# A change to a kernel

A Trainium2 kernel in raw Bass. Each change is traced through the code before it is run; then its result is given, and at the end why.

## The inputs

From the reference program:

~~~python
kernel_name = 'mk_conv_preact_d2_conv_nhwc1024_r4_ba72b6'
~~~

The reference program's inputs, by name, type and shape:

~~~text
x: float32 [8, 16, 16, 256]
L0_conv_w_qkv0: float32 [256, 768]
L0_conv_w_out0: float32 [256, 256]
L0_conv_w_qkv1: float32 [256, 768]
L0_conv_w_out1: float32 [256, 256]
L1_conv_Wq: float32 [256, 256]
L1_conv_bq: float32 [256]
L1_conv_Wk: float32 [256, 256]
L1_conv_bk: float32 [256]
L1_conv_Wv: float32 [256, 256]
L1_conv_bv: float32 [256]
L1_conv_Wo: float32 [256, 256]
L1_conv_bo: float32 [256]
L1_conv_sigma: float32 [1]
~~~

## The kernel

This version passes the check below. Parts that the changes do not touch are left out, as marked.

~~~python
import concourse.bass as bass
from concourse import mybir
from contextlib import ExitStack
FP32 = mybir.dt.float32
FP32R = mybir.dt.float32r
INT32 = mybir.dt.int32
ALU = mybir.AluOpType
ACT = mybir.ActivationFunctionType
AX = mybir.AxisListType
BATCHES, SIDE, DIM = 8, 16, 256
TOKENS = SIDE * SIDE
P = 128
TT = TOKENS // P
CC = DIM // P
# ... lines 15 to 17 left out
QUAD = 32
QUADS = P // QUAD
# ... lines 20 to 29 left out
GROUPS = TOKENS // QUAD
TURN = 2 * FOUR + QUAD
AHEAD, AGAIN = "ahead", "again"
ONLY_X, ONLY_X1, BOTH = slice(0, 1), slice(1, 2), slice(0, 2)
def tile_of(n):
    return 1 - n // TT, n % TT
def build(nc, x, w_qkv0, w_out0, w_qkv1, w_out1, wq, bq, wk, bk, wv, bv, wo, bo, sigma, out):
    with ExitStack() as ctx:
# ... lines 38 to 73 left out
        ident = sb("ident", [P, P])
# ... lines 75 to 83 left out
        x_blocks = sb("x_blocks", [P, CC, GROUPS, QUAD])
# ... lines 85 to 125 left out
        y_out = sb("y_out", [P, CC, GROUPS, QUAD])
        bias_col = sb("bias_col", [P, CC])
        move_gate = sb("move_gate", [P, 1])
        near_banks = [ctx.enter_context(nc.psum_tensor(f"bank{i}", [P, 512], FP32)) for i in range(2)]
        tiled = ctx.enter_context(nc.psum_tensor("tiled", [P, 2, 2, 512], FP32))
        far_banks = [ctx.enter_context(nc.psum_tensor(f"bank{i}", [P, 512], FP32)) for i in (6, 7)]
        bank = near_banks + [tiled[:, axis, half, :] for axis in range(2) for half in range(2)] + far_banks
        first_bank, stat_bank = [bank[0], bank[3]], bank[1]
        proj_bank, q_bank, y_bank = [bank[1], bank[0], bank[6], bank[3]], [bank[4], bank[5]], bank[2]
        t_bank, vp_banks, s_bank, at_bank, pv_bank = bank[1], [bank[0], bank[6]], bank[7], bank[7], bank[7]
        fold_bank, column_bank = bank[7], bank[6]
        last_y_bank, last_row_bank = [bank[2], bank[4]], bank[3]
        last_t_bank, last_vp_banks = [bank[0], bank[2]], [bank[6], bank[7]]
        last_s_bank, last_at_bank, last_pv_bank = [bank[3], bank[0]], [bank[2], bank[6]], [bank[7], bank[3]]
        t_last, at_last, y_last, x1b_last = x_in, q[:, 0, :, :], q[:, 1, :, :], k_v[:, 0, 0, :, :]
        vp_last = x_blocks[:, :, :, :].rearrange("p c g a -> p c (g a)")
        xt_first = attn
        x_loaded, x_half_loaded, stored = sem("x_loaded"), sem("x_half_loaded"), sem("stored")
        w_loaded = [sem(f"w_loaded{i}") for i in range(2)]
        qk_loaded, first_half_ready = sem("qk_loaded"), sem("first_half_ready")
        wout_loaded, l1_loaded, bias_loaded = sem("wout_loaded"), sem("l1_loaded"), sem("bias_loaded")
        iota_done, const_step, consts_ready = sem("iota_done"), sem("const_step"), sem("consts_ready")
        blank_ready = sem("blank_ready")
        head_ready = sem("head_ready")
        w_hi_done, w_split = sem("w_hi_done"), sem("w_split")
        fold_ready, fold_hi_done, fold_split = sem("fold_ready"), sem("fold_hi_done"), sem("fold_split")
        wot_ready, wot_done, bias_step = sem("wot_ready"), sem("wot_done"), sem("bias_step")
        r_split = sem("r_split")
        xt_ready, x_flipped, x_moved, y_flipped = sem("xt_ready"), sem("x_flipped"), sem("x_moved"), sem("y_flipped")
        blocks_loaded, last_row_ready = sem("blocks_loaded"), sem("last_row_ready")
        norm_step, stat_in, stat_sum = sem("norm_step"), sem("stat_in"), sem("stat_sum")
        var_ready, rstd_ready, coef_ready = sem("var_ready"), sem("rstd_ready"), sem("coef_ready")
        xn_ready = [sem(f"xn_ready{k}") for k in range(2)]
        xn_hi_done = [sem(f"xn_hi_done{k}") for k in range(2)]
        xn_split = [sem(f"xn_split{k}") for k in range(2)]
        turned = sem("turned")
        kv_proj, kv_taken = sem("kv_proj"), sem("kv_taken")
        v_cleared, v_placed = sem("v_cleared"), [sem(f"v_placed{axis}") for axis in range(2)]
        q_proj, q_taken = sem("q_proj"), sem("q_taken")
        pe_waited = sem("pe_waited")
        kv_ready, o_ready = sem("kv_ready"), sem("o_ready")
        kv_masked, kv_masked_act = sem("kv_masked"), sem("kv_masked_act")
        o_flipped = sem("o_flipped")
        o_hi_done, o_lo_done = sem("o_hi_done"), sem("o_lo_done")
        y_ready, x1_ready, x1b_ready = sem("y_ready"), sem("x1_ready"), sem("x1b_ready")
        t_ready, t_hi_done, t_lo_done = sem("t_ready"), sem("t_hi_done"), sem("t_lo_done")
        row_done = sem("row_done")
        vp_ready, vp_hi_done, vp_lo_done = sem("vp_ready"), sem("vp_hi_done"), sem("vp_lo_done")
        s_ready, logits_done, max_ready = sem("s_ready"), sem("logits_done"), sem("max_ready")
        exp_done, sums_inverted = sem("exp_done"), sem("sums_inverted")
        soft_step, attn_ready = sem("soft_step"), sem("attn_ready")
        at_ready, at_hi_done, at_lo_done = sem("at_ready"), sem("at_hi_done"), sem("at_lo_done")
        pv_ready, out_ready = sem("pv_ready"), sem("out_ready")
        last_o_taken = sem("last_o_taken")
        x1_half, last_norm, last_hi, last_split = sem("x1_half"), sem("last_norm"), sem("last_hi"), sem("last_split")
        last_t_ready, last_t_taken, last_v_taken = sem("last_t_ready"), sem("last_t_taken"), sem("last_v_taken")
        last_logits, last_max, last_exp, last_inverse = sem("last_logits"), sem("last_max"), sem("last_exp"), sem("last_inverse")
        last_scaled, last_weights_ready = sem("last_scaled"), sem("last_weights_ready")
        last_at_ready, last_at_taken, last_pv_ready, last_y_ready = (sem("last_at_ready"), sem("last_at_taken"),
                                                                     sem("last_pv_ready"), sem("last_y_ready"))
        x_dram = x.rearrange("b h w d -> b (h w) d")
# ... lines 187 to 199 stand in the diff
            def store_y(b):
                sp.wait_ge(y_flipped, b + 2)
                for g in range(QUADS):
                    sp.dma_start(blocks_of(out_dram, b)[g], y_out[g * QUAD:(g + 1) * QUAD, :, :, :]).then_inc(stored, 16)
            sp.dma_start(x_in[:, 0, :], x_dram[0, 0:P, :]).then_inc(x_loaded, 16)
            sp.dma_start(wl1[:, 0, :, :], wq.rearrange("(c p) n -> p c n", p=P)).then_inc(qk_loaded, 16)
            for axis, w in ((1, w_qkv1), (0, w_qkv0)):
                sp.dma_start(wqkv_in[:, axis, 0, :], w[0:P, :]).then_inc(w_loaded[axis], 16)
            sp.dma_start(wl1[:, 2, :, :], wo.rearrange("(c p) n -> p c n", p=P)).then_inc(l1_loaded, 16)
            for i, vector in enumerate((bq, bv)):
                sp.dma_start(bias_in[:, i, :], vector.rearrange("(c p) -> p c", p=P), allow_slow_non_contiguous=True).then_inc(bias_loaded, 16)
            sp.dma_start(wk_in[:, :, DIM], bk.rearrange("(c p) -> p c", p=P), allow_slow_non_contiguous=True).then_inc(bias_loaded, 16)
            sp.dma_start(sig[:, :], sigma.rearrange("(a n) -> a n", a=1).partition_broadcast(P)).then_inc(bias_loaded, 16)
            load_x(0)
            sp.dma_start(bo_row[:, :], bo.rearrange("(a n) -> a n", a=1).partition_broadcast(P)).then_inc(bias_loaded, 16)
            for axis, w in ((1, w_out1), (0, w_out0)):
                for j in range(QUADS):
                    four = j if axis == 0 else j ^ 1
                    sp.dma_start(wout_in[j * QUAD:(j + 1) * QUAD, axis, :, :],
                                 w[four * FOUR:(four + 1) * FOUR, :].rearrange("(a p) n -> p a n", a=2)).then_inc(wout_loaded, 16)
            def place_v(b, axis, sequences=range(SEQS)):
                sp.wait_ge(kv_taken, TILES * b + TT * (2 - axis))
                for s in sequences:
                    tokens = slice(s * SIDE, (s + 1) * SIDE)
                    sp.dma_start(v_wide[tokens, axis, :, s % NEAR, :], k_v[tokens, axis, :, 1, :]).then_inc(v_placed[axis], 16)
            def next_x(b, source):
                sp.wait_ge(x_flipped, b)
                load_x(source)
            def batch(b, has_two, x_ahead):
                place_v(b + 1, 1)
                place_v(b + 1, 0)
                if has_two:
                    store_y(b - 2)
                if x_ahead:
                    next_x(b + 3, LAST if x_ahead == AGAIN else b + 3)
            next_x(1, 1)
            sp.wait_ge(v_cleared, 1)
            place_v(0, 1, range(NEAR, SEQS))
            sp.wait_ge(v_cleared, 2)
            place_v(0, 0, range(SEQS - FEW))
            next_x(2, 2)
            batch(0, False, AHEAD)
            batch(1, False, AHEAD)
            with sp.Fori(2, BATCHES - 3) as b:
                batch(b, True, AHEAD)
# ... lines 245 to 254 stand in the diff
            pool.iota(iota_row[:, :], [[0, 1]], base=0, channel_multiplier=1).then_inc(iota_done, 1)
            for i, pattern in ((0, [[1, 256]]), (3, [[1, 32], [0, 8]]), (1, [[1, 16], [0, 16]]), (2, [[0, 16], [1, 16]])):
                pool.iota(iota_j[:, i, :], pattern, base=0, channel_multiplier=0).then_inc(iota_done, 1)
            def turn(b):
                if not (isinstance(b, int) and b == 0):
                    pool.wait_ge(q_proj, 2 * b)
                pool.wait_ge(xn_hi_done[0], b)
                pool.tensor_tensor(xn_lo[0][:, :, :], xn[0][:, :, :], xn_hi[0][:, :, :].bitcast(FP32), ALU.subtract).then_inc(xn_split[0], 1)
                for c in range(CC):
                    pool.tensor_tensor(xt_lo[:, c, :].rearrange("p (w h) -> p w h", w=SIDE), by_axis(xn[0][:, c, :], 0),
                                       by_axis(xn_hi[0][:, c, :].bitcast(FP32), 0), ALU.subtract)
                for c in range(CC):
                    last = pool.tensor_copy(xt_hi[:, c, :].rearrange("p (w h) -> p w h", w=SIDE), by_axis(xn_hi[0][:, c, :], 0))
                last.then_inc(turned, 1)
            def inverse_root(n, ks):
                pool.wait_ge(var_ready, n + 1)
                pool.tensor_tensor(rstd[:, ks, :], var_eps[:, ks, :], minus_half[:, ks, :], ALU.pow).then_inc(rstd_ready, 1)
            pool.memset(minus_half[:, :, :], -0.5).then_inc(iota_done, 1)
            def clear(axis):
                for t in range(TT):
                    for n in range(0, NEAR, 2):
                        last = pool.memset(v_wide[:, axis, t, n:n + 2, :], 0.0)
                last.then_inc(v_cleared, 1)
            pool.wait_ge(consts_ready, 1)
            clear(1)
            pool.wait_ge(iota_done, 6)
            inverse_root(0, ONLY_X)
            clear(0)
            def batch(b, has_prev):
                turn(b + 1)
                if has_prev:
                    add_bias(b - 1)
                    weights(b - 1)
                else:
                    pool.wait_ge(bias_step, 6)
                pool.wait_ge(x_flipped, b + 3)
                pool.wait_ge(x1_ready, b + 1)
                pool.tensor_tensor(move_gate[:, :], minus_half[:, 0, 0:1], minus_half[:, 0, 0:1], ALU.add)
                pool.tensor_copy(res[0][:, :, :], res[1][:, :, :]).then_inc(x_moved, 1)
                pool.wait_ge(x_moved, 2 * b + 1)
                pool.tensor_tensor(move_gate[:, :], minus_half[:, 0, 0:1], minus_half[:, 0, 0:1], ALU.add)
# ... lines 296 to 318 left out
            inverse_root(LAST + 2, ONLY_X1)
        @block.scalar
        def _(act):
# ... lines 322 to 355 left out
            def split_o(b, axis):
                act.wait_ge(o_flipped, 4 * b + 4 - axis)
                for p in range(CC):
                    last = act.activation(by_axis(o_hi[:, axis, p, :], axis), flipped(axis, p), ACT.Copy)
                last.then_inc(o_hi_done, 1)
# ... lines 361 to 374 left out
            def high_values(b, t):
                act.wait_ge(vp_ready, TT * b + t + 1)
                act.activation(vp_hi[:, t, :], vp_banks[t][:, 0:DIM], ACT.Copy).then_inc(vp_hi_done, 1)
            def batch(b, has_prev):
# ... lines 379 to 383 left out
                split_o(b, 1)
                split_o(b, 0)
# ... lines 386 to 417 left out
            def high_out():
                act.wait_ge(wout_loaded, 2 * QUADS * 16)
# ... lines 420 to 440 left out
                tokens = slice(s * SIDE, (s + 1) * SIDE)
                act.dma_start(v_wide[tokens, 0, :, s % NEAR, :], k_v[tokens, 0, :, 1, :]).then_inc(v_placed[0], 16)
            act.wait_ge(consts_ready, 2)
            take_q(0, 0, DIM ** -0.5)
            take_q(0, 1, DIM ** -0.5)
            normalise(0, 1)
            mask_kv(0)
            high_out()
            batch(0, False)
            with act.Fori(1, LAST) as b:
                batch(b, True)
            mask_kv(LAST)
            high_t(LAST - 1)
            high_values(LAST - 1, 0)
            high_values(LAST - 1, 1)
            split_o(LAST, 1)
            act.wait_ge(o_flipped, 4 * BATCHES)
            act.activation(by_axis(o_last[:, 0, :], 0), flipped(0, 0), ACT.Copy).then_inc(last_o_taken, 1)
            exponentials(LAST - 1, 0)
            exponentials(LAST - 1, 1)
            act.wait_ge(sums_inverted, LAST)
            for t in range(TT):
                last = act.activation(attn[:, t, :], exp_col[:, t, :], ACT.Copy, scale=inv_sum[:, 1, t:t + 1])
            last.then_inc(soft_step, 1)
            act.wait_ge(coef_ready, LAST + 3)
            act.wait_ge(xn_split[1], LAST)
            act.activation(xn[1][:, 0, :], x1[:, 0, :], ACT.Identity, bias=nbias[:, 1, 0:1], scale=rstd[:, 1, 0:1]
                           ).then_inc(last_norm, 1)
            act.wait_ge(last_norm, 1)
            act.activation(xn_hi[1][:, 0, :], xn[1][:, 0, :], ACT.Copy).then_inc(last_hi, 1)
            split_attn(LAST - 1, bank[4])
            act.wait_ge(last_t_ready, 1)
            act.activation(t_last[:, 0, :], last_t_bank[0][:, 0:TOKENS], ACT.Identity, bias=c1[:, 0:1]).then_inc(last_t_taken, 1)
            for t in range(TT):
                act.wait_ge(vp_ready, TT * LAST + t + 1)
                act.activation(vp_last[:, t, :], last_vp_banks[t][:, 0:DIM], ACT.Copy).then_inc(last_v_taken, 1)
            for t in range(TT):
                act.wait_ge(last_max, t + 1)
                act.activation(exp_row[:, t, :], log_row[:, t, :], ACT.Exp, bias=neg_max[:, 0, t:t + 1], accum_out=exp_sum[:, 0, t:t + 1])
                act.activation(exp_col[:, t, :], log_col[:, t, :], ACT.Exp, bias=neg_max[:, 1, t:t + 1], accum_out=exp_sum[:, 1, t:t + 1]
                               ).then_inc(last_exp, 1)
# ... lines 482 to 487 stand in the diff
            def const(inst):
                inst.then_inc(const_step, 1)
                steps[0] += 1
                dve.wait_ge(const_step, steps[0])
            dve.memset(scratch[:, 1, 0:P], 0.0).then_inc(blank_ready, 1)
            for c in range(CC):
                dve.memset(y_turned[:, c, 0:P], 0.0).then_inc(stored, STORE)
            dve.memset(y_turned[:, :, P:TOKENS], 0.0).then_inc(out_ready, 1)
            dve.wait_ge(iota_done, 1)
            for i, (shift_by, keep) in enumerate(((0, 0x7f), (4, 0x7f), (0, 15), (3, 0x7f))):
                dve.tensor_scalar(part_i[:, i:i + 1], iota_row[:, :], shift_by, keep, ALU.logical_shift_right, ALU.bitwise_and)
            const(dve.tensor_scalar(head_i[:, :], iota_row[:, :], 4, 3, ALU.logical_shift_right, ALU.bitwise_and))
            dve.tensor_copy(pi[:, :], part_i[:, :])
            dve.wait_ge(iota_done, 3)
            dve.tensor_copy(ji[:, 0, :], iota_j[:, 0, :])
            const(dve.tensor_copy(ji[:, 3, :], iota_j[:, 3, :]))
            dve.tensor_scalar(ident[:, :], ji[:, 0, 0:P], pi[:, 0:1], None, ALU.is_equal)
            dve.tensor_scalar(group_avg[:, :], ji[:, 3, 0:P], pi[:, 3:4], 1.0 / GROUP, ALU.is_equal, ALU.mult).then_inc(consts_ready, 1)
            def flip_x(b, dst):
                dve.wait_ge(blocks_loaded, STORE * (b + 1))
                if dst is x_new and not (isinstance(b, int) and b == 2):
                    dve.wait_ge(x_moved, 2 * (b - 2))
                dve.transpose(dst[:, :, :].rearrange("p c n -> p (c n)"), x_blocks[:, :, :, :].rearrange("p c g a -> p (c g a)")
                              ).then_inc(x_flipped, 1)
            def flip_y(b):
                dve.wait_ge(out_ready, b + 2)
                dve.wait_ge(stored, STORE * (b + 2))
                dve.transpose(y_out[:, :, :, :].rearrange("p c g a -> p (c g a)"), y_turned[:, :, :].rearrange("p c n -> p (c n)")
                              ).then_inc(y_flipped, 1)
            def moments_of(k, src):
                for c in range(CC):
                    last = dve.bn_stats(moments[:, k, c, :], src[c])
                return last
            def statistics(n, ks, last):
                last.then_inc(norm_step, 1)
                dve.wait_ge(norm_step, 4 * n + 1)
                dve.memset(gate[:, :], 0.0)
                for k in range(ks.start, ks.stop):
                    for c in range(CC):
                        last = dve.bn_aggr(mv[:, k, c, :], moments[:, k, c, :])
                last.then_inc(stat_in, 1)
            def spread(n, ks):
                cols = slice(ks.start * CC, ks.stop * CC)
                dve.wait_ge(stat_sum, 2 * n + 1)
                dve.tensor_copy(gmean[:, ks, :].rearrange("p k c -> p (k c)"), stat_bank[:, cols]).then_inc(norm_step, 1)
                dve.wait_ge(norm_step, 4 * n + 2)
                dve.tensor_tensor(shift[:, 0, ks, :], mv[:, ks, :, 0], gmean[:, ks, :], ALU.subtract).then_inc(norm_step, 1)
                dve.wait_ge(norm_step, 4 * n + 3)
                dve.tensor_tensor(shift[:, 1, ks, :], shift[:, 0, ks, :], shift[:, 0, ks, :], ALU.mult).then_inc(norm_step, 1)
                dve.wait_ge(norm_step, 4 * n + 4)
                dve.tensor_tensor(shift[:, 0, ks, :], shift[:, 1, ks, :], mv[:, ks, :, 1], ALU.add).then_inc(stat_in, 1)
# ... lines 539 to 562 left out
            def flip_o(axis, t):
                dve.transpose(o_turned[:, axis, t * QUADS:(t + 1) * QUADS, 0:2 * FOUR],
                              tiled[:, axis, t, :].rearrange("p (g k) -> p g k", k=2 * FOUR)).then_inc(o_flipped, 1)
            def flip_outputs(b):
                dve.wait_ge(o_ready, TT * b + 1)
                flip_o(1, 0)
                flip_o(0, 0)
                dve.wait_ge(o_ready, TT * b + 2)
                flip_o(1, 1)
                flip_o(0, 1)
            def flipped(axis, p):
                return o_turned[:, axis, :, :].rearrange("p g k -> p (g k)").rearrange("p (s k) -> p s k", s=SIDE)[:, :, p * PAIR:p * PAIR + SIDE]
            def split_o(b, axis):
                dve.wait_ge(o_hi_done, 2 * b + 2 - axis)
                for p in range(CC):
                    last = dve.tensor_tensor(by_axis(o_lo[:, axis, p, :], axis), flipped(axis, p),
                                             by_axis(o_hi[:, axis, p, :].bitcast(FP32), axis), ALU.subtract)
                last.then_inc(o_lo_done, 1)
            def logits(b, t):
                dve.wait_ge(row_done, TT * (b + 1))
                dve.wait_ge(s_ready, TT * (b + 1))
                dve.scalar_tensor_tensor(log_row[:, t, :], s_bank[:, t * TOKENS + t * P:t * TOKENS + (t + 1) * P],
                                         row_term[:, t:t + 1], row_mask[:, :], ALU.add, ALU.add)
                dve.scalar_tensor_tensor(log_col[:, t, :], s_bank[:, t * TOKENS:(t + 1) * TOKENS],
                                         row_term[:, t:t + 1], col_mask[:, t, :], ALU.add, ALU.add).then_inc(logits_done, 1)
            def maxima(b):
                dve.wait_ge(logits_done, TT * (b + 1))
                dve.tensor_reduce(neg_max[:, 0, :], log_row[:, :, :], AX.X, ALU.max, negate=True)
                dve.tensor_reduce(neg_max[:, 1, :], log_col[:, :, :], AX.X, ALU.max, negate=True).then_inc(max_ready, 1)
            def split_attn(b, src=at_bank):
                dve.wait_ge(at_hi_done, b + 1)
                dve.tensor_tensor(at_lo[:, :, :, :].rearrange("p j i q -> p (j i q)"), src[:, :],
                                  at_hi[:, :, :, :].rearrange("p j i q -> p (j i q)").bitcast(FP32), ALU.subtract).then_inc(at_lo_done, 1)
            def final_sum(b, src=pv_bank):
                dve.wait_ge(pv_ready, b + 1)
                dve.wait_ge(x1b_ready, b + 1)
                dve.tensor_tensor(y_turned[:, :, :].rearrange("p c n -> p (c n)"), src[:, :],
                                  x1b[:, :, :].rearrange("p c n -> p (c n)"), ALU.add).then_inc(out_ready, 1)
            def invert_sums(b):
                dve.wait_ge(exp_done, TT * (b + 1))
                dve.reciprocal(inv_sum[:, :, :], exp_sum[:, :, :]).then_inc(sums_inverted, 1)
            def low_t(b):
                dve.wait_ge(t_hi_done, b + 1)
                for c in range(CC):
                    last = dve.scalar_tensor_tensor(t_lo[:, c, :], t_bank[:, c * TOKENS:(c + 1) * TOKENS], c1[:, c:c + 1],
# ... lines 608 to 615 stand in the diff
                if has_prev:
                    split_x(b + 1)
                    low_t(b - 1)
                    low_values(b - 1, 0)
                    low_values(b - 1, 1)
                flip_outputs(b)
                if has_prev:
                    logits(b - 1, 0)
                    logits(b - 1, 1)
                else:
                    low_out()
                split_o(b, 1)
                if has_prev:
                    maxima(b - 1)
                split_o(b, 0)
                if has_prev:
                    flip_y(b - 2)
                flip_x(b + 2, x_new)
                if has_prev:
                    invert_sums(b - 1)
                else:
                    make_mask(2)
                dve.wait_ge(x_flipped, b + 3)
                moments_of(0, [x_new[:, c, :] for c in range(CC)])
                dve.wait_ge(y_ready, b + 1)
                dve.wait_ge(x1b_ready, b)
                if has_prev:
                    dve.wait_ge(x_moved, 2 * b)
                dve.tensor_tensor(x1[:, :, :].rearrange("p c n -> p (c n)"), y_bank[:, :],
                                  res[0][:, :, :].rearrange("p c n -> p (c n)"), ALU.add).then_inc(x1_ready, 1)
                dve.wait_ge(x1_ready, b + 1)
                statistics(b + 2, BOTH, moments_of(1, [x1[:, c, :] for c in range(CC)]))
                spread(b + 2, BOTH)
                if has_prev:
                    split_attn(b - 1)
                variance(b + 2, BOTH)
                coefficients(b + 2, BOTH)
                split_x1(b)
                if not has_prev:
                    low_values_weights()
                mask_kv(b + 1)
# ... lines 657 to 675 left out
            def take_columns():
                dve.wait_ge(fold_ready, 2)
                dve.tensor_copy(s0[:, :], column_bank[:, DIM:DIM + 1]).then_inc(bias_step, 1)
                const(dve.tensor_tensor(scratch[:, :, 0:P], column_bank[:, 0:DIM].rearrange("p (c n) -> p c n", c=CC),
                                        ident[:, :].unsqueeze(1).broadcast_to([P, CC, P]), ALU.mult))
                const(dve.tensor_reduce(c1[:, :], scratch[:, :, 0:P], AX.X, ALU.add))
                const(dve.tensor_tensor(scratch[:, :, 0:P], fold_bank[:, DIM:2 * DIM].rearrange("p (c n) -> p c n", c=CC),
                                        ident[:, :].unsqueeze(1).broadcast_to([P, CC, P]), ALU.mult))
                dve.tensor_reduce(r_col[:, :], scratch[:, :, 0:P], AX.X, ALU.add).then_inc(bias_step, 1)
                const(dve.tensor_tensor(bias_out[:, :], fold_bank[:, 0:DIM], bo_row[:, :], ALU.add))
                const(dve.tensor_tensor(scratch[:, :, 0:P], bias_out[:, :].rearrange("p (c n) -> p c n", c=CC),
                                        ident[:, :].unsqueeze(1).broadcast_to([P, CC, P]), ALU.mult))
# ... lines 688 to 705 left out
            spread(0, ONLY_X)
# ... lines 707 to 715 left out
                              ALU.mult, ALU.add).then_inc(first_half_ready, 1)
            dve.wait_ge(first_half_ready, 1)
            dve.wait_ge(xn_ready[0], 1)
            for c in (1, 0):
                last = dve.tensor_copy(xt_first[:, c, :].rearrange("p (w h) -> p w h", w=SIDE), by_axis(xn[0][:, c, :], 0))
            last.then_inc(turned, 1)
            flip_x(0, res[0])
            low_qkv(1)
            low_qkv(0)
            low_g()
            dve.wait_ge(bias_loaded, 5 * 16)
            dve.memset(scratch[:, 0, 0:P], 1.0).then_inc(bias_step, 1)
            dve.wait_ge(bias_step, 1)
            for c in range(CC):
                dve.tensor_scalar(bk_rep[:, c, :], scratch[:, 0, 0:P], wk_in[:, c, DIM:DIM + 1], None, ALU.mult)
                dve.tensor_scalar(bq_rep[:, c, :], scratch[:, 0, 0:P], bias_in[:, 0, c:c + 1], None, ALU.mult)
                last = dve.tensor_scalar(bv2_rep[:, c, :], scratch[:, 0, 0:P], bias_in[:, 1, c:c + 1], 2.0, ALU.mult, ALU.mult)
            last.then_inc(bias_step, 1)
            dve.wait_ge(bias_step, 2)
            const(dve.tensor_tensor(neg_gw[:, :], sig[:, :], sig[:, :], ALU.mult))
            const(dve.tensor_scalar(neg_gw[:, :], neg_gw[:, :], -2.0, None, ALU.mult))
            dve.reciprocal(neg_gw[:, :], neg_gw[:, :])
            for t in range(TT):
                last = dve.tensor_scalar(hcol[:, t:t + 1], pi[:, 1:2], float(t * SIDE // TT), None, ALU.add)
            const(last)
            masks = [(row_mask[:, :], P, 2, pi[:, 2:3], 1, pi[:, 1:2])]
            masks += [(col_mask[:, t, :], TOKENS, 1, hcol[:, t:t + 1], 2, pi[:, 2:3]) for t in range(TT)]
            make_mask(0)
            take_wo()
            make_mask(1)
            flip_x(1, res[1])
            dve.wait_ge(x_flipped, 2)
            statistics(1, ONLY_X, moments_of(0, [res[1][:, c, :] for c in range(CC)]))
            spread(1, ONLY_X)
            variance(1, ONLY_X)
            coefficients(1, ONLY_X)
            mask_kv(0)
            split_x(1)
            take_columns()
            batch(0, False)
# ... lines 756 to 771 stand in the diff
                dve.wait_ge(y_ready, LAST + c + 1)
                dve.tensor_tensor(x1[:, c, :], last_y_bank[c][:, 0:TOKENS], res[0][:, c, :], ALU.add).then_inc(done, 1)
# ... lines 774 to 781 stand in the diff
                own = attn[:, t, t * P:(t + 1) * P]
                last = dve.scalar_tensor_tensor(own, exp_row[:, t, :], inv_sum[:, 0, t:t + 1], own, ALU.mult, ALU.add)
            last.then_inc(attn_ready, 1)
            coefficients(LAST + 2, ONLY_X1)
            dve.wait_ge(coef_ready, LAST + 3)
            dve.tensor_scalar(xn[1][:, 1, :], x1[:, 1, :], rstd[:, 1, 1:2], nbias[:, 1, 1:2],
                              ALU.mult, ALU.add).then_inc(last_split, 1)
            dve.wait_ge(last_split, 1)
            dve.tensor_copy(xn_hi[1][:, 1, :], xn[1][:, 1, :]).then_inc(last_split, 1)
            dve.wait_ge(last_split, 2)
            dve.tensor_tensor(xn_lo[1][:, 1, :], xn[1][:, 1, :], xn_hi[1][:, 1, :].bitcast(FP32), ALU.subtract).then_inc(last_split, 1)
            dve.wait_ge(last_hi, 1)
            dve.tensor_tensor(xn_lo[1][:, 0, :], xn[1][:, 0, :], xn_hi[1][:, 0, :].bitcast(FP32), ALU.subtract).then_inc(last_split, 1)
            split_attn(LAST - 1, bank[4])
            dve.wait_ge(last_row_ready, 1)
            dve.tensor_tensor(x1b_last[:, :, :], last_row_bank[:, :].rearrange("p (t d) -> p t d", t=TT),
# ... lines 798 to 805 stand in the diff
                dve.scalar_tensor_tensor(log_row[:, t, :], last_s_bank[t][:, t * P:(t + 1) * P], row_term[:, t:t + 1], row_mask[:, :],
                                         ALU.add, ALU.add).then_inc(last_logits, 1)
                dve.scalar_tensor_tensor(log_col[:, t, :], last_s_bank[t][:, 0:TOKENS], row_term[:, t:t + 1], col_mask[:, t, :],
                                         ALU.add, ALU.add).then_inc(last_logits, 1)
                dve.wait_ge(last_logits, 2 * t + 1)
                dve.tensor_reduce(neg_max[:, 0, t:t + 1], log_row[:, t, :], AX.X, ALU.max, negate=True)
                dve.wait_ge(last_logits, 2 * t + 2)
                dve.tensor_reduce(neg_max[:, 1, t:t + 1], log_col[:, t, :], AX.X, ALU.max, negate=True).then_inc(last_max, 1)
            for t in range(TT):
                dve.wait_ge(last_exp, t + 1)
                dve.reciprocal(inv_sum[:, :, t], exp_sum[:, :, t]).then_inc(last_inverse, 1)
                dve.wait_ge(last_inverse, t + 1)
                dve.tensor_scalar(attn[:, t, :], exp_col[:, t, :], inv_sum[:, 1, t:t + 1], None, ALU.mult).then_inc(last_scaled, 1)
                dve.wait_ge(last_scaled, t + 1)
                own = attn[:, t, t * P:(t + 1) * P]
                dve.scalar_tensor_tensor(own, exp_row[:, t, :], inv_sum[:, 0, t:t + 1], own, ALU.mult, ALU.add).then_inc(last_weights_ready, 1)
            final_sum(LAST - 1, bank[5])
            flip_y(LAST - 1)
            dve.wait_ge(x1b_ready, BATCHES)
            for t in range(TT):
                dve.wait_ge(last_pv_ready, t + 1)
                dve.tensor_tensor(y_last[:, t, :], last_pv_bank[t][:, 0:DIM], x1b_last[:, t, :], ALU.add).then_inc(last_y_ready, 1)
        @block.tensor
        def _(pe):
            def product(dst, pairs, first=True, final=True):
                passes = [(a, b) for (a_hi, a_lo), (b_hi, b_lo) in pairs
                          for a, b in ((a_hi, b_hi), (a_hi, b_lo), (a_lo, b_hi))]
                for i, (a, b) in enumerate(passes):
                    last = pe.matmul(dst, a, b, start=(first and i == 0), stop=(final and i == len(passes) - 1))
                return last
            def transpose_tokens(src, dst):
                for c in range(CC):
                    for t in range(TT):
                        last = pe.transpose(dst[:, c * TOKENS + t * P:c * TOKENS + (t + 1) * P],
                                            src[:, t, c * P:(c + 1) * P], ident[:, :])
                return last
            def group_mean(n, ks):
                pe.wait_ge(stat_in, 2 * n + 1)
                pe.matmul(stat_bank[:, ks.start * CC:ks.stop * CC], group_avg[:, :], mv[:, ks, :, 0].rearrange("p k c -> p (k c)"),
                          start=True, stop=True).then_inc(stat_sum, 1)
            def group_variance(n, ks):
# ... lines 847 to 849 left out
            def keep_busy(count, source=ident, dst=bank[5]):
                for i in range(count):
                    pe.matmul(dst[:, (i % 4) * P:(i % 4 + 1) * P], source[:, 0:P], source[:, 0:P], start=True, stop=True)
# ... lines 853 to 905 left out
            def queries(b):
# ... lines 907 to 909 left out
                for t in range(TT):
                    for quad in range(QUADS):
                        tokens = slice(t * P + quad * QUAD, t * P + (quad + 1) * QUAD)
                        near = 2 * (quad % 2)
                        for axis in range(2):
                            for c in range(CC):
                                for r in range(HALVES):
                                    rows, j = slice(FOUR * r, FOUR * (r + 1)), 2 * c + (r if axis == 0 else 1 - r)
                                    last = pe.matmul(tiled[j * QUAD:(j + 1) * QUAD, axis, t, quad * P:(quad + 1) * P],
# ... lines 919 to 944 left out
            def project_values(b, t):
# ... lines 946 to 948 left out
                product(vp_banks[t][:, 0:WIDE],
                        [((xn_hi[1][:, c, t * P:(t + 1) * P], xn_lo[1][:, c, t * P:(t + 1) * P]),
                          (wvo_hi[:, c, :], wvo_lo[:, c, :])) for c in range(CC)]).then_inc(vp_ready, 1)
# ... lines 952 to 956 left out
            def transpose_weights(b, dst=at_bank):
                pe.wait_ge(attn_ready, b + 1)
                for j in range(TT):
                    for i in range(TT):
                        last = pe.transpose(dst[:, (j * TT + i) * P:(j * TT + i + 1) * P],
                                            attn[:, i, j * P:(j + 1) * P], ident[:, :])
# ... lines 963 to 972 left out
            def transpose_wo():
                pe.wait_ge(l1_loaded, 2 * 16)
                pe.wait_ge(fold_split, 1)
                for e in range(CC):
                    for o in range(CC):
                        last = pe.transpose(fold_bank[:, e * DIM + o * P:e * DIM + (o + 1) * P], wl1[:, 2, o, e * P:(e + 1) * P], ident[:, :])
# ... lines 979 to 1036 left out
            def transpose_first():
                pe.wait_ge(consts_ready, 1)
                for t in range(TT):
                    pe.wait_ge((x_loaded, x_half_loaded)[t], 16)
                    for c in range(CC):
                        last = pe.transpose(first_bank[c][:, c * TOKENS + t * P:c * TOKENS + (t + 1) * P],
                                            x_in[:, t, c * P:(c + 1) * P], ident[:, :])
# ... lines 1044 to 1051 left out
                    pe.wait_ge(w_loaded[1], 32)
                    pe.wait_ge(xn_ready[0], 1)
                    pe.wait_ge(first_half_ready, 1)
                if i == TT:
                    pe.wait_ge(w_loaded[0], 32)
                    pe.wait_ge(turned, 1)
                plain(proj_bank[i][:, :], [(x_first[:, c, t * P:(t + 1) * P], wqkv_in[:, axis, c, DIM:3 * DIM]) for c in range(CC)]
                      ).then_inc(kv_proj, 1)
            def first_q(i):
                axis = 1 - i
                x_first = xt_first if axis == 0 else xn[0]
                for m in range(CC):
                    last = plain(q_bank[i][:, m * TOKENS:(m + 1) * TOKENS],
                                 [(wqkv_in[:, axis, c, m * P:(m + 1) * P], x_first[:, c, :]) for c in range(CC)])
                last.then_inc(q_proj, 1)
            pe.wait_ge(blank_ready, 1)
            keep_busy(5, scratch[:, 1, :])
            transpose_first()
            keep_busy(2)
            group_mean(0, ONLY_X)
            keep_busy(1)
            pe.wait_ge(qk_loaded, 2 * 16)
            group_variance(0, ONLY_X)
            for m in range(CC):
                for e in range(CC):
                    last = fold_g(m, e)
            last.then_inc(fold_ready, 1)
            for i in range(TILES):
                first_kv(i)
            transpose_wo()
            first_q(0)
            first_q(1)
            key_value(0, 1)
            group_mean(1, ONLY_X)
            fold_columns()
            group_variance(1, ONLY_X)
            key_value(0, 0)
            fold_row()
            batch(0, False)
            with pe.Fori(1, LAST) as b:
                batch(b, True)
# ... lines 1093 to 1098 stand in the diff
                product(last_y_bank[m][:, 0:TOKENS], [((wout_hi[:, 1, p, cols], wout_lo[:, 1, p, cols]), (o_hi[:, 1, p, :], o_lo[:, 1, p, :]))
                                                      for p in range(CC)], final=False)
            pe.wait_ge(last_o_taken, 2)
            for m in range(CC):
                for c in range(CC):
                    last = pe.matmul(last_y_bank[m][:, 0:TOKENS], wout_in[:, 0, c, m * P:(m + 1) * P], o_last[:, c, :],
                                     start=False, stop=(c == CC - 1))
                last.then_inc(y_ready, 1)
            keep_busy(6)
            group_mean(LAST + 2, ONLY_X1)
            for t in range(TT):
                for c in range(CC):
                    last = pe.transpose(last_row_bank[:, t * DIM + c * P:t * DIM + (c + 1) * P], x1[:, c, t * P:(t + 1) * P], ident[:, :])
            last.then_inc(last_row_ready, 1)
            keep_busy(1)
            group_variance(LAST + 2, ONLY_X1)
            keep_busy(2)
            transpose_weights(LAST - 1, bank[4])
            keep_busy(3)
            pe.wait_ge(logits_done, TT * LAST)
            pe.wait_ge(last_split, 2)
            pe.wait_ge(last_hi, 1)
            for m in range(CC):
                dst, cols = last_t_bank[m][:, m * TOKENS:(m + 1) * TOKENS], slice(m * P, (m + 1) * P)
                pe.matmul(dst, g_hi[:, 1, cols], xn_hi[1][:, 1, :], start=True, stop=False)
                pe.matmul(dst, g_lo[:, 1, cols], xn_hi[1][:, 1, :], start=False, stop=False)
                pe.matmul(dst, g_hi[:, 0, cols], xn_hi[1][:, 0, :], start=False, stop=False)
                pe.matmul(dst, g_lo[:, 0, cols], xn_hi[1][:, 0, :], start=False, stop=False)
                if m == 0:
                    pe.wait_ge(last_split, 4)
                pe.matmul(dst, g_hi[:, 1, cols], xn_lo[1][:, 1, :], start=False, stop=False)
                pe.matmul(dst, g_hi[:, 0, cols], xn_lo[1][:, 0, :], start=False, stop=True).then_inc(last_t_ready, 1)
            def last_values(t):
                product(last_vp_banks[t][:, 0:WIDE],
                        [((xn_hi[1][:, c, t * P:(t + 1) * P], xn_lo[1][:, c, t * P:(t + 1) * P]),
                          (wvo_hi[:, c, :], wvo_lo[:, c, :])) for c in range(CC)]).then_inc(vp_ready, 1)
            def last_scores(t):
                pe.wait_ge(last_t_taken, 2)
                for c in range(CC):
                    last = pe.matmul(last_s_bank[t][:, 0:TOKENS], t_last[:, c, t * P:(t + 1) * P], xn[1][:, c, :],
                                     start=(c == 0), stop=(c == CC - 1))
# ... lines 1140 to 1143 left out
            weighted_values(LAST - 1, bank[5])
            for t in range(TT):
                pe.wait_ge(last_weights_ready, t + 1)
                if t == 1:
                    pe.wait_ge(last_v_taken, TT)
                for j in range(TT):
                    last = pe.transpose(last_at_bank[t][:, j * P:(j + 1) * P], attn[:, t, j * P:(j + 1) * P], ident[:, :])
                last.then_inc(last_at_ready, 1)
                pe.wait_ge(last_at_taken, t + 1)
                pe.wait_ge(last_v_taken, TT)
# ... lines 1154 to 1178 left out
~~~

## The check

Each version is built for the chip and then run in the instruction-level simulator with its race detector on. The run must end, and the outputs must be finite and agree with the reference within bounds. A version can fail by a data race, a semaphore race, a deadlock, NaN or inf, wrong values, a read of memory that it has not written, or a refusal by the build. The simulator fills memory that was never written with NaN and refuses most reads of bytes that still belong to an earlier tile. The race detector takes semaphore waits and drains, with what follows from them, as order. Queue order serves between TensorE's matmuls and transposes, except in the row-tile case below; on another engine it does not order a compute instruction's write after an earlier compute instruction's read, whatever the distance. It also counts as data races, when nothing orders them, two engines on one PSUM bank and 32-partition quadrant, reads included; two matmuls from different row tiles of one tiling mode into one bank and quadrant; and two Pool instructions in which different Q7 cores both read or both write the same 16 partitions, the cores being counted from each operand's start partition. A wait on an engine's compute instruction covers its earlier compute instructions. Most reads of SBUF or PSUM bytes last written under another tensor's name are refused, padding included.

## Change 1, to the kernel above

~~~diff
--- before.py
+++ after.py
@@ -187,13 +187,13 @@
         out_dram = out.rearrange("b h w d -> b (h w) d")
         def by_axis(ap, axis):
             return ap.rearrange("p (h w) -> p w h", h=SIDE) if axis == 0 else ap.rearrange("p (h w) -> p h w", h=SIDE)
+        def blocks_of(ap, b):
+            return ap[bass.ds(b, 1), :, :].rearrange("z (t l) (c g a) -> g l c (z t) a", l=QUAD, c=CC, a=QUAD)
         LAST = BATCHES - 1
         STORE = 16 * QUADS
         block = ctx.enter_context(nc.Block())
         @block.sync
         def _(sp):
-            def blocks_of(ap, b):
-                return ap[bass.ds(b, 1), :, :].rearrange("z (t l) (c g a) -> g l c (z t) a", l=QUAD, c=CC, a=QUAD)
             def load_x(b):
                 for g in range(QUADS):
                     sp.dma_start(x_blocks[g * QUAD:(g + 1) * QUAD, :, :, :], blocks_of(x_dram, b)[g]).then_inc(blocks_loaded, 16)
@@ -245,10 +245,11 @@
             batch(BATCHES - 3, True, AGAIN)
             batch(BATCHES - 2, True, None)
             store_y(LAST - 2)
-            store_y(LAST - 1)
-            for t in range(TT):
-                sp.wait_ge(last_y_ready, t + 1)
-                sp.dma_start(out_dram[LAST, t * P:(t + 1) * P, :], y_last[:, t, :]).then_inc(stored, 16)
+            sp.wait_ge(y_flipped, LAST + 1)
+            for g in range(QUADS // 2):
+                sp.dma_start(blocks_of(out_dram, LAST - 1)[g], y_out[g * QUAD:(g + 1) * QUAD, :, :, :]).then_inc(stored, 16)
+            sp.wait_ge(last_y_ready, TT)
+            sp.dma_start(out_dram[LAST, P:TOKENS, :], y_last[:, 1, :]).then_inc(stored, 16)
             sp.wait_ge(stored, STORE * (LAST + 2) + 16 * TT)
         @block.gpsimd
         def _(pool):
@@ -482,6 +483,11 @@
             for t in range(TT):
                 act.wait_ge(last_at_ready, t + 1)
                 act.activation(at_last[:, t, :], last_at_bank[t][:, 0:TOKENS], ACT.Copy).then_inc(last_at_taken, 1)
+            act.wait_ge(y_flipped, LAST + 1)
+            for g in range(QUADS // 2, QUADS):
+                act.dma_start(blocks_of(out_dram, LAST - 1)[g], y_out[g * QUAD:(g + 1) * QUAD, :, :, :]).then_inc(stored, 16)
+            act.wait_ge(last_y_ready, 1)
+            act.dma_start(out_dram[LAST, 0:P, :], y_last[:, 0, :]).then_inc(stored, 16)
         @block.vector
         def _(dve):
             steps = [0]
@@ -608,8 +614,12 @@
                                                     t_hi[:, c, :].bitcast(FP32), ALU.add, ALU.subtract)
                 last.then_inc(t_lo_done, 1)
             def low_values(b, t):
+                row_terms(b, t)
+                value_lows(b, t)
+            def row_terms(b, t):
                 dve.wait_ge(vp_hi_done, TT * b + t + 1)
                 dve.tensor_scalar(row_term[:, t:t + 1], vp_banks[t][:, DIM:DIM + 1], s0[:, :], None, ALU.add).then_inc(row_done, 1)
+            def value_lows(b, t):
                 dve.tensor_tensor(vp_lo[:, t, :], vp_banks[t][:, 0:DIM], vp_hi[:, t, :].bitcast(FP32), ALU.subtract
                                   ).then_inc(vp_lo_done, 1)
             def batch(b, has_prev):
@@ -756,16 +766,15 @@
             with dve.Fori(1, LAST) as b:
                 batch(b, True)
             low_t(LAST - 1)
-            low_values(LAST - 1, 0)
-            low_values(LAST - 1, 1)
             flip_outputs(LAST)
+            split_o(LAST, 1)
             dve.wait_ge(o_flipped, 4 * BATCHES)
             dve.tensor_copy(by_axis(o_last[:, 1, :], 0), flipped(0, 1)).then_inc(last_o_taken, 1)
-            split_o(LAST, 1)
+            for t in range(TT):
+                row_terms(LAST - 1, t)
             logits(LAST - 1, 0)
             logits(LAST - 1, 1)
             maxima(LAST - 1)
-            flip_y(LAST - 2)
             dve.wait_ge(x1b_ready, LAST)
             dve.wait_ge(x_moved, 2 * LAST)
             for c, done in ((0, x1_half), (1, x1_ready)):
@@ -774,8 +783,10 @@
                 dve.wait_ge(done, 1 if c == 0 else BATCHES)
                 last = dve.bn_stats(moments[:, 1, c, :], x1[:, c, :])
             statistics(LAST + 2, ONLY_X1, last)
+            value_lows(LAST - 1, 0)
+            spread(LAST + 2, ONLY_X1)
             invert_sums(LAST - 1)
-            spread(LAST + 2, ONLY_X1)
+            value_lows(LAST - 1, 1)
             variance(LAST + 2, ONLY_X1)
             dve.wait_ge(soft_step, LAST)
             for t in range(TT):
@@ -798,8 +809,9 @@
                               bias_out[:, :].unsqueeze(1).broadcast_to([P, TT, DIM]), ALU.add).then_inc(x1b_ready, 1)
             dve.wait_ge(last_t_ready, 2)
             dve.tensor_scalar(t_last[:, 1, :], last_t_bank[1][:, TOKENS:2 * TOKENS], c1[:, 1:2], None, ALU.add).then_inc(last_t_taken, 1)
-            for t in range(TT):
-                dve.wait_ge(last_v_taken, t + 1)
+            flip_y(LAST - 2)
+            for t in range(TT):
+                dve.wait_ge(vp_ready, TT * LAST + t + 1)
                 dve.tensor_scalar(row_term[:, t:t + 1], last_vp_banks[t][:, DIM:DIM + 1], s0[:, :], None, ALU.add).then_inc(row_done, 1)
                 dve.wait_ge(row_done, TT * LAST + t + 1)
                 dve.wait_ge(s_ready, TT * LAST + t + 1)
@@ -1093,6 +1105,7 @@
             queries(LAST)
             scores(LAST - 1, 0)
             scores(LAST - 1, 1)
+            keep_busy(5, ident, bank[1])
             pe.wait_ge(o_lo_done, 2 * LAST + 1)
             for m in range(CC):
                 cols = slice(m * P, (m + 1) * P)
~~~

### Trace

1. The diff, in order.
- `blocks_of` moves out of the sync block to the level above.
- The SP tail now stores groups 0 and 1 of batch LAST-1 and half t=1 of batch LAST. It touches `y_out`, `y_last`, `stored`, `y_flipped` and `last_y_ready`.
- The ACT tail stores groups 2 and 3 and half t=0.
- `low_values` splits into `row_terms` (reads column DIM of `vp_banks[t]`, increments `row_done`) and `value_lows` (increments `vp_lo_done`).
- The DVE tail moves `split_o(LAST, 1)` ahead of the `o_last` copy, moves `row_terms` after it, and removes the early `flip_y(LAST - 2)`.
- `value_lows(LAST-1, 0)` and `(LAST-1, 1)` go around `spread` and `invert_sums`.
- `flip_y(LAST - 2)` reappears before the last logits, and the wait on `last_v_taken` becomes `dve.wait_ge(vp_ready, TT * LAST + t + 1)`.
- PE gains `keep_busy(5, ident, bank[1])`.

2. Is `blocks_of` still visible to its users? It is defined before `block`, so the SP and ACT functions both close over it. It uses only `QUAD`, `CC` and `bass.ds`. `blocks_of(out_dram, LAST - 1)` passes a Python int, and the view is the one `store_y` used. The names resolve.

3. Counts on `stored`, with LAST=7 and STORE=64. Two DVE memsets give 2·64. Batches 0 to 5 stored by SP give 6·64, making 8·64. `flip_y(6)` waits for `STORE * (b + 2)` = 8·64, which is met. Batch 6 then adds 2·16 from SP and 2·16 from ACT, making 9·64. The two last halves add 32. The final wait is 9·64 + 32, the exact total.
Could an ACT or SP tail increment satisfy the wait of `flip_y(6)` early? Both issue only after `y_flipped` reaches 8. Since `flip_y(-1)` is the first flip, `flip_y(6)` makes it 8. So those increments follow that wait.

4. Store data. Partitions 0–63 of `y_out` go from SP and 64–127 from ACT, both after `wait_ge(y_flipped, LAST + 1)`. The last halves: ACT waits `last_y_ready` 1 for t=0, SP waits 2 for t=1. Increment 1 comes from the t=0 tensor_tensor, so each DMA reads finished bytes. A DMA issued from ACT is permitted, and the DRAM ranges are disjoint.

5. Moved `split_o(LAST, 1)`: it waits `o_hi_done` ≥ 15. ACT's `split_o(LAST, 1)` waits `o_flipped` ≥ 4·7+4-1 = 31, the flips (1,0), (0,0), (1,1). That covers both axis-1 flips, which is all this subtraction reads of `o_turned`. ACT does not need any later DVE step to get there: before it come `mask_kv(LAST)`, `high_t` and `high_values`, which need PE products. No cycle shows in the printed lines.

6. Moved `row_terms(6, t)`: it waits `vp_hi_done` 13 then 14. At t=0 DVE reads bank 0, and ACT's read for t=1 is of bank 6, which are different banks. At t=1 ACT has finished bank 6. The logits that follow wait `row_done` ≥ 14, both increments made. This closes.

7. Deferred `value_lows` still read banks 0 and 6. The next printed writers are `last_t_bank[0]` = bank 0, after `last_split` ≥ 2, and `last_vp_banks[0]` = bank 6, also after it in PE order. `last_split` comes from DVE after both `value_lows`, and a wait on an instruction covers the earlier ones. `last_y_bank` is banks 2 and 4, `last_row_bank` is 3. The `vp_hi_done` wait precedes them in DVE order. No writer overtakes these reads.

8. Late `flip_y(5)`: it waits `out_ready` 7 and `stored` 7·64, which is 2 plus batches 0 to 4, all available. It reads `y_turned`; `final_sum(LAST - 1, bank[5])` overwrites it later. Between them DVE waits `last_logits`, incremented by later DVE instructions, so the read is complete. SP's `store_y(5)` waits `y_flipped` 7, simply later. `flip_y(6)` waits for its stores. Ordered.

9. `keep_busy(5, ident, bank[1])` writes bank 1, which is `t_bank` and `stat_bank`. DVE's `low_t(6)` and ACT's `high_t(6)` read it earlier. The scores that precede the new matmuls need `t_lo`, but the waits of `scores` are in left-out lines, so nothing is claimed from them. The next reader is `spread`, after `group_mean` rewrites its columns with `start=True`. `ident` is a [P, P] SBUF operand written long before.

10. The changed wait before the last row terms. DVE now runs:
`dve.wait_ge(vp_ready, TT * LAST + t + 1)`, then `tensor_scalar(row_term[:, t:t + 1], last_vp_banks[t][:, DIM:DIM + 1], ...)`.
ACT runs, unchanged: `act.wait_ge(vp_ready, TT * LAST + t + 1)`, then `act.activation(vp_last[:, t, :], last_vp_banks[t][:, 0:DIM], ACT.Copy).then_inc(last_v_taken, 1)`.
For t=0 both wait for `vp_ready` 15, then both read bank 6, all 128 partitions. For t=1 both wait for 16 and read bank 7. Before the change DVE waited for `last_v_taken` t+1, the completion of exactly that ACT read.

11. Does another path order the t=0 pair? DVE's preceding waits are `last_t_ready` 2 (PE), then those of `flip_y(5)`: `out_ready` (DVE) and `stored` 7·64 (old stores). None follows ACT's `vp_last` read. In the other direction, ACT waits `last_t_ready` 1 and `vp_ready`, nothing that DVE increments after its row-term read. ACT's next wait, `last_max`, comes after its value reads. The pair at t=0 has no edge either way.

12. Does t=1 get one? DVE passes `s_ready` 15, for which PE waited `last_t_taken` 2. Those increments come from the `t_last` writes, which precede ACT's value reads in ACT order, so they do not cover them. PE waits `last_v_taken` only later, before the t=1 transposes of the new weights and before the matmuls into `last_pv_bank`, and those need DVE's own `last_weights_ready`. So t=1 is also open.

13. Does read against read count? The Trainium skill's PSUM page says that ScalarE and VectorE reads on one bank and quadrant at once raise the collision error, even in disjoint columns. The check counts it too, reads included. Column 256 against columns 0–255 is no escape, since both lie in one 2 KiB bank.

14. Weighing. The stores, the flip move, the reordered lows and the semaphore totals hold on the printed lines. Nothing printed points to a deadlock, an unwritten read or a refused operand, and the values would be right if nothing collided. The fault is the unordered ACT and DVE reads of banks 6 and 7 once `vp_ready` is the only gate. It is unordered on every schedule, because no semaphore links the two. The forecast is that the race detector reports a PSUM bank conflict in the tail of the last batch.

Verdict before the run: it fails with a data race (chance of passing: 4 in 100).

### Result

The version failed with a data race.

~~~text
PsumBankConflict: PSUM bank conflict (core 0): Activation READ(bank6) and the earlier DVE READ(bank6) both use PSUM bank 6, partitions 0-31, and nothing orders them: the earlier instruction is DVE instruction #445 and engine Activation is only synchronized with DVE instructions through #440.
Prior Instruction I-1017 : DVE TensorScalarPtr wait:S[vp_ready]>=15 out=[dt.float32@row_term_set:[[2, 128], [1, 1]]] in=[dt.float32@bank6_set+256:[[512, 128], [1, 1]], dt.float32@s0_set:[[1, 128], [1, 1]]] op0=AluOpType.add reverse0=False op1=AluOpType.bypass reverse1=False apply_transpose=False is_tensor_scalar_addr=False is_scalar_tensor_tensor=False is_tensor_tensor_scan=False negate_second_output=False  update:S[row_done]++1
Current Instruction I-585 : ACT Activation wait:S[vp_ready]>=15 out=[dt.float32@x_blocks_set:[[512, 128], [1, 256]]] in=[dt.float32@bank6_set:[[512, 128], [1, 256]], 0, 1, 0] func=ActivationFunctionType.Copy  update:S[last_v_taken]++1
~~~

## Trying a fix

Steps 10 to 13 found this fault: DVE TensorScalarPtr I-1017 and Activation I-585 both wait only for vp_ready>=15 and read bank6, at column 256 and at columns 0-255. The t=1 pair on bank 7 is equally open. The DVE wait must be last_v_taken again, which orders both pairs.

~~~diff
--- before.py
+++ after.py
@@ -812,5 +812,5 @@
             flip_y(LAST - 2)
             for t in range(TT):
-                dve.wait_ge(vp_ready, TT * LAST + t + 1)
+                dve.wait_ge(last_v_taken, t + 1)
                 dve.tensor_scalar(row_term[:, t:t + 1], last_vp_banks[t][:, DIM:DIM + 1], s0[:, :], None, ALU.add).then_inc(row_done, 1)
                 dve.wait_ge(row_done, TT * LAST + t + 1)
~~~

Each DVE row term now follows the completed ACT copy of the same bank, for t=0 and t=1. ACT reaches that copy through last_t_ready and vp_ready, neither of which needs the waiting row term, so no cycle appears. No count changes. The split stores, the late flip_y(LAST - 2) and the deferred lows remain. The main risk is a second fault behind this one, likely at bank 1, where the new keep_busy relies on left-out waits of scores. Chance of passing: 87 in 100.

The patched version passed the check.

The run confirms that the restored wait cures the bank 6 race, and no second fault showed; the patched version was not run on a chip. It gives up the overlap of each DVE row term with ACT's copy from the same bank and keeps the rest of the change. "The DVE wait must be last_v_taken again" is too strong: ACT could instead wait for `row_done` at `TT * LAST + t + 1` before each copy. The bank 7 half was not tested alone.

## Why change 1 failed

The deciding rule is that two engines may not use one PSUM bank and quadrant unordered, reads included. It comes from the check, and the PSUM page agrees. Before the change, ACT's copy incremented the count that DVE waited for, so DVE's read came after it. On trn2, reads that overlap in time raise `PSUM_COLLISION` and mostly return wrong data, so a chip can be harmed; whether these two overlap is not run.

The trace in hindsight. Steps 10, 11 and 13 decided it: the shared gate, no edge in either direction, and read against read counting. The result confirms the bank 6 pair of step 11. Step 12's bank 7 pair was not reported by any run, and the patched version orders it as well. Step 12 puts both `last_t_taken` increments in ACT order, but one is DVE's own, from its write of `t_last[:, 1, :]`; neither follows ACT's value reads, so its conclusion stands. The calls that step 7 places after the `last_split` wait are left out, but `last_values` is defined only after that wait and its matmuls, so they cannot come earlier. The patched version keeps every other edit, so the stores split over two engines, the moved `flip_y(LAST - 2)`, the deferred `value_lows` and the matmuls into bank 1 passed the simulator together.

To carry over. When a wait on another engine's completed PSUM read is replaced by a wait on the producer, check that something else still orders the two engines' accesses to that bank and quadrant; disjoint columns and read-only access do not excuse the pair.
